# A change to a kernel

A Trainium2 kernel in raw Bass. Each change is traced through the code before it is run; then its result is given, and at the end why.

## The inputs

From the reference program:

~~~python
kernel_name = 'mk_gnn_ffn_d1_gnn_r64_75e456'
~~~

The reference program's inputs, by name, type and shape:

~~~text
x: float32 [10000, 1024]
src: int32 [5000]
dst: int32 [5000]
L0_gnn_rms_w: float32 [1024]
L0_gnn_W_down: float32 [1024, 256]
L0_gnn_Wl: float32 [256, 256]
L0_gnn_Wr: float32 [256, 256]
L0_gnn_att: float32 [4, 64]
L0_gnn_W_up: float32 [256, 1024]
L0_ffn_expert_tokens: float32 [8, 1024]
L0_ffn_W1: float32 [8, 1024, 64]
L0_ffn_b1: float32 [8, 64]
L0_ffn_W2: float32 [8, 64, 64]
L0_ffn_b2: float32 [8, 64]
L0_ffn_W3: float32 [8, 64, 1024]
L0_ffn_b3: float32 [8, 1024]
~~~

## The kernel

This version passes the check below. Parts that the changes do not touch are left out, as marked.

~~~python
from contextlib import ExitStack
import concourse.bass as bass
from concourse import mybir
N, D = 10000, 1024
E = 5000
HID, H = 256, 4
HD = HID // H
NE, EH = 8, 64
P, J = 125, 4
G = P * J
NG = N // G
KD = D // 128
KH = HID // 128
MF = NE * EH // 128
HALF = 512
# ... lines 16 to 18 left out
TD = 4
CB = 4
NB = NC // CB
SPLIT = 112
LN_EPS, RMS_EPS = 1e-5, 1e-6
SLOPE = 0.2
TABLE = N + E // 2
CPG = NC // NG
MAPW = 100
HV = HID + H
FAR = -1.0e38
PAIRS = NE * NE
CAP = 10240
TT = 256
# ... lines 33 to 39 stand in the diff
SENT = 520
F32, F32R, BF16, I32 = mybir.dt.float32, mybir.dt.float32r, mybir.dt.bfloat16, mybir.dt.int32
ALU = mybir.AluOpType
ACT = mybir.ActivationFunctionType
AX = mybir.AxisListType
def wait(engine, sem, value):
    if isinstance(value, int) and value <= 0:
        return
    engine.wait_ge(sem, value)
def build(nc, x, src, dst, rms_w, w_down, wl, wr, att, w_up, tok, w1, b1, w2, b2, w3, b3, out):
    ctx = ExitStack()
    with ctx:
        origin = (nc.sbuf_base + 31) // 32 * 32
        def put(name, shape, dt, at):
            return nc.alloc_sbuf_tensor_at(name, shape, dt, offset=origin + at)
        def run_of(at, *items):
            made = []
            for name, shape, dt in items:
                made.append(put(name, shape, dt, at))
                size = 2 if dt == BF16 else 4
                for n in shape[1:]:
                    size *= n
                at += (size + 31) // 32 * 32
            return (*made, at)
        def sem(name):
            return ctx.enter_context(nc.semaphore(name))
        psum = ctx.enter_context(nc.psum_tensor("psum", [128, 8 * HALF], F32))
        bank = [psum[:, HALF * i:HALF * (i + 1)] for i in range(8)]
# ... lines 68 to 71 left out
        (att_bc, stat, mv, var, rstd, nbias, tok_st, tok_c, s0, sig, neg_half, pos_half, rmsw, tie, pair_mask,
         tri, not_before, ones, base, bcap, summing, m2_hi, m2_lo, from_idx, tok_id, score, rank, sel, slot,
         t_col, dup_mask, dup_rest, scat_idx, row_of_edge, idx_now, row_now, atb) = run_of(
# ... lines 75 to 77 left out
            ("tok_st", [128, KD, 128], F32R), ("tok_c", [128, KD, NE], F32), ("s0", [P, NG, J, NE], F32),
            ("sig", [P, NG, J], F32), ("neg_half", [P, J], F32), ("pos_half", [P, J], F32), ("rmsw", [128, KD], F32),
# ... lines 80 to 82 left out
            ("m2_lo", [128, KH, NE], F32R), ("from_idx", [P, NG, J], I32), ("tok_id", [P, NG, J], I32),
            ("score", [P, J, NE], F32), ("rank", [P, J, NE], F32), ("sel", [P, J, NE], F32),
            ("slot", [P, 2, J], I32), ("t_col", [P, 1], F32), ("dup_mask", [2 * NE, 1], F32),
            ("dup_rest", [2 * NE, 1], F32), ("scat_idx", [P, NC], I32), ("row_of_edge", [P, NC], I32),
            ("idx_now", [P, J], I32), ("row_now", [P, CPG], I32))
        (dst_col, dst_next_col, src_idx, dst_idx, trash, last_of_chunk, eq_last, earlier,
         pe_pair, pexp, flags, through, chunk_flags, at0) = run_of(
            atb,
            ("dst_col", [P + 1, NC], F32), ("dst_next_col", [P, NC], F32), ("src_idx", [P, NC], I32),
            ("dst_idx", [P, NC], I32), ("trash", [P, 1], F32),
            ("last_of_chunk", [NC, 1], F32), ("eq_last", [P, NC], F32), ("earlier", [NC, NC], F32),
            ("pe_pair", [P, 2, H, NC], F32), ("pexp", [P, 2, H, NC], F32), ("flags", [2 * NC, 2, P], F32),
            ("through", [2 * NC, 2, P], F32), ("chunk_flags", [2 * NC, 2, H], F32))
        (beats, ties, onehot, steps, slot_f, edges_end) = run_of(
# ... lines 97 to 107 stand in the diff
            at0,
            ("ident", [128, 128], F32), ("b3_hl", [128, D], F32R), ("sel_t", [128, NE, NE], F32),
            ("b1p", [128, NE, NE], F32), ("b2p", [128, NE, NE], F32), ("b_raw", [128, 2, NE], F32),
            ("tile_tab", [1, 4, NT], I32))
        wup_hi, wup_lo, w1_tab, at2 = run_of(
            at1,
            ("wup_hi", [128, KH, D], F32R), ("wup_lo", [128, KH, D], F32R),
            ("w1_tab", [128, NE, 2, KD, EH], F32R))
        wup_raw = put("wup_raw", [128, KH, D], F32, at1 + KH * D * 4)
        w1_raw = put("w1_raw", [128, NE, 2, KD, EH], F32, at1 + 2 * KH * D * 4)
        xt_hi, xt_lo, _ = run_of(at1, ("xt_hi", [128, KD, TT], F32R), ("xt_lo", [128, KD, TT], F32R))
        w2_tab, at3 = run_of(at2, ("w2_tab", [128, SLOTS, 2 * EH], F32R))
        w2_raw = put("w2_raw", [128, SLOTS, 2 * EH], F32, at2)
        (ax, axn, axt_hi, axt_lo, ht_hi, ht_lo, trow, wd_hi, wd_lo, wlr_hi, wlr_lo, a_end) = run_of(
            at2,
            ("ax", [P, 2, J * D], F32), ("axn", [P, 2, J, D], F32),
# ... lines 124 to 126 left out
            ("wd_hi", [128, KD, HID], F32R), ("wd_lo", [128, KD, HID], F32R),
            ("wlr_hi", [128, KH, 2 * HID], F32R), ("wlr_lo", [128, KH, 2 * HID], F32R))
        wd_raw = put("wd_raw", [128, KD, HID], F32, a_end - 2 * KH * 2 * HID * 4 - KD * HID * 4)
        wlr_raw = put("wlr_raw", [128, KH, 2 * HID], F32, a_end - KH * 2 * HID * 4)
        (idx_rows, idx_f, tok_rows, b3_raw, b3_hi, b3_lo, own_rows, sc_t, sentinel, before_raw, ones_raw,
         rest_raw, bcap_i, p_i, setup_end) = run_of(
            at1,
            ("idx_rows", [2 * NC, 3, P + 1], I32), ("idx_f", [2 * NC, 3, P + 1], F32), ("tok_rows", [NE, D], F32),
            ("b3_raw", [2 * NE, D], F32), ("b3_hi", [2 * NE, D], F32R), ("b3_lo", [2 * NE, D], F32),
# ... lines 136 to 139 left out
        xls, xld, dst_row, at4 = run_of(
            at2, ("xls", [P + 1, NC, HV], F32), ("xld", [P, NC, HID], F32), ("dst_row", [P + 1, E], I32))
        td, msg, at5 = run_of(
            at4, ("td", [P, TD, CG, 2 * HID], F32), ("msg", [P, 2, 2, CG, HID], F32))
        zmat, _ = run_of(at5, ("zmat", [P, NC, NC], F32))
        wup_t, b_end = run_of(at5, ("wup_t", [128, KD, HID], F32))
        max_t, seg, tips, tip_row, carried, carried_t, _ = run_of(
            at4, ("max_t", [2 * NC, 2, P], F32), ("seg", [2 * NC, 2, 2, P], F32), ("tips", [2 * NC, 2, 2], F32),
            ("tip_row", [H, 3, 2 * NC], F32), ("carried", [H, 2, 2 * NC + 1], F32), ("carried_t", [2 * NC, 2, H], F32))
        (smat, tot, rden, lsb, carry, _) = run_of(
            at4,
            ("smat", [P + 1, 2, CB, P], F32), ("tot", [P, CB, H], F32),
            ("rden", [P, CB, H], F32), ("lsb", [NC, HV], F32), ("carry", [NC, HV], F32))
        (cx1, cx2, agg, aggt_hi, aggt_lo, c_end) = run_of(
            at3,
            ("cx1", [P, J, ROW], F32), ("cx2", [P, J, ROW], F32), ("agg", [P, 2, J, HID], F32),
# ... lines 156 to 165 stand in the diff
        assert origin + max(a_end, b_end, r_end) <= nc.sbuf_usable_end, (a_end, b_end, r_end, nc.sbuf_usable_end - origin)
        consts = sem("consts")
        raw_idx, raw_small, raw_wa, raw_wlr, raw_wc = (
            sem("raw_idx"), sem("raw_small"), sem("raw_wa"), sem("raw_wlr"), sem("raw_wc"))
        raw_dst_row, raw_w2 = sem("raw_dst_row"), sem("raw_w2")
        setup_v, setup_t, setup_p = sem("setup_v"), sem("setup_t"), sem("setup_p")
        first_loaded = [sem(f"first_loaded{j}") for j in range(J)]
        ax_loaded = [sem("ax_loaded0"), sem("ax_loaded1")]
        a_bn, a_aggr, a_var, a_rstd, a_nb = sem("a_bn"), sem("a_aggr"), sem("a_var"), sem("a_rstd"), sem("a_nb")
        a_xn, a_tp, a_hi, a_lo, a_mm = sem("a_xn"), sem("a_tp"), sem("a_hi"), sem("a_lo"), sem("a_mm")
        a_hhi, a_hlo, a_lr = sem("a_hhi"), sem("a_hlo"), sem("a_lr")
        a_ev_s, a_ev_v = sem("a_ev_s"), sem("a_ev_v")
        t_stored = [sem("t_stored0"), sem("t_stored1")]
        gathered = [sem(f"gathered{t}") for t in range(TD)]
# ... lines 180 to 197 left out
        list_put = [sem("list_put0"), sem("list_put1")]
        cleared = sem("cleared")
        c_atp, c_ahi, c_alo, c_scm, c_up, c_upv = (
            sem("c_atp"), sem("c_ahi"), sem("c_alo"), sem("c_scm"), sem("c_up"), sem("c_upv"))
        c_bn, c_aggr, c_var, c_rstd, c_nb = sem("c_bn"), sem("c_aggr"), sem("c_var"), sem("c_rstd"), sem("c_nb")
        c_score, c_route, c_oh = sem("c_score"), sem("c_route"), sem("c_oh")
        c_rk1, c_prod, c_rk2, c_slot = sem("c_rk1"), sem("c_prod"), sem("c_rk2"), sem("c_slot")
        w2_hi, w2_lo = sem("w2_hi"), sem("w2_lo")
        turns = sem("turns")
        r_col, r_row, r_tab = sem("r_col"), sem("r_row"), sem("r_tab")
        idx_loaded = [sem(f"idx_loaded{b}") for b in range(2)]
        r_clear = sem("r_clear")
        rows_in = [sem(f"rows_in{b}") for b in range(NR)]
        rows_out = [sem(f"rows_out{b}") for b in range(NR)]
# ... lines 212 to 220 stand in the diff
        t_g = table[0:N, :].rearrange("(g p j) d -> g p (j d)", p=P, j=J)
        t_half = table[:, :].rearrange("n (a d) -> (n a) d", a=2)
        t_edge = t_half[2 * N:2 * N + E, :].rearrange("(p c) d -> p c d", p=P)
        T_A, S_A, H_A, X_A = bank[0:3], bank[3], bank[4:6], bank[6:8]
        BANK_A = [0, 1, 2, 0, 1, 2, 0, 1]
        BACK_A = [1, 1, 4, 2, 2, 2, 2, 2]
        UP, T_C, SC, RK = bank[0:4], bank[4:6], bank[6], bank[7]
        T_R, H1, H2, Y = bank[0:2], bank[2], bank[3], bank[4:8]
        ranks = RK[0:P, 0:J * PAIRS].rearrange("p (j b) -> p j b", j=J)
        x1_g = rows_x1[:, :].rearrange("(g p j) d -> g p (j d)", p=P, j=J)
        def w2_part(t, a):
            return st_w2[EH * a:EH * (a + 1), t % 2, :, EH * a:EH * (a + 1)]
        S0 = 3
        def messages(par):
            return psum[0:P, 2 * CG * HID * par:2 * CG * HID * (par + 1)].rearrange(
                "p (k c d) -> p k c d", k=2, c=CG)
        WP0, WPIECES = 4, 2 * KH + KD
        def weight_piece(n):
            if n < 2 * KH:
                k, cols = n // 2, slice(HALF * (n % 2), HALF * (n % 2 + 1))
# ... lines 241 to 262 left out
        def _(sp):
# ... lines 264 to 268 left out
            for j in range(J):
                for rows in (slice(0, SPLIT), slice(SPLIT, P)):
                    sp.dma_start(ax[rows, 0, D * j:D * (j + 1)], x_g[0, rows, D * j:D * (j + 1)]
# ... lines 272 to 292 left out
            for n, rows in enumerate((b1, b2)):
                for a in range(2):
                    sp.dma_start(b_raw[EH * a:EH * (a + 1), n, :], rows.rearrange("e h -> h e"),
# ... lines 296 to 311 left out
            for k in range(KD):
# ... lines 313 to 318 left out
            def load_cx(g):
                for rows in (slice(0, SPLIT), slice(SPLIT, P)):
                    sp.dma_start(cx[g % 3][rows, :, 0:D],
                                 x_g[g, rows, :].rearrange("p (j d) -> p j d", j=J)).then_inc(cx_loaded[g % 3], 16)
# ... lines 323 to 337 left out
            def store_x1(g):
# ... lines 339 to 342 left out
                for rows in (slice(0, SPLIT), slice(SPLIT, P)):
                    sp.dma_start(x1_g[g, rows, :], cx[b][rows, :, :].rearrange("p j d -> p (j d)")
# ... lines 345 to 354 left out
            def load_list(t):
                off = sp.value_load(tile_tab[0:1, 0, t:t + 1], min_val=0, max_val=(PAIRS + 1) * CAP - TT)
                if t >= NI:
                    sp.wait_ge(rows_out[(t - NI) % NR], 32 * ((t - NI) // NR + 1))
                wait(sp, idx_loaded[t % 2], 16 * (t // 2))
                sp.dma_start(idx_in[:, t % NI, :],
                             lists[bass.ds(off, TT), :].rearrange("(p s) a -> p (s a)", s=NS)
                             ).then_inc(idx_loaded[t % 2], 16)
            def upper_w2(t):
                slot = sp.value_load(tile_tab[0:1, 2, t:t + 1], min_val=0, max_val=SLOTS - 1)
                wait(sp, r_h2, t - 1)
                wait(sp, w2_up, 16 * t)
                sp.dma_start(w2_part(t, 1).bitcast(F32),
                             w2_tab[EH:2 * EH, bass.ds(slot, 1), :].rearrange("p a (v k) -> p (a v) k", v=2).bitcast(F32)
                             ).then_inc(w2_up, 16)
            def load_w3(t):
# ... lines 371 to 377 stand in the diff
            sp.wait_ge(r_tab, 1)
            for par in range(2):
                sp.wait_ge(list_put[par], 16 * J * (NG // 2))
            for t in range(AHEAD):
                load_list(t)
            for b in range(3):
                sp.wait_ge(x1_put[b], 32 * ((NG - b + 2) // 3))
            load_w3(0)
            load_w3(1)
            sp.wait_ge(w2_lo, 1)
            sp.wait_ge(cleared, 3)
            upper_w2(0)
            load_w3(2)
            load_list(AHEAD)
            load_list(AHEAD + 1)
            for t in range(NT):
                if t + 1 < NT:
                    upper_w2(t + 1)
                if t + N3 < NT:
                    load_w3(t + N3)
                if t + AHEAD + 2 < NT:
                    load_list(t + AHEAD + 2)
            for b in range(NR):
                sp.wait_ge(rows_out[b], 32 * ((NT - b + NR - 1) // NR))
        @block.gpsimd
        def _(pool):
            pool.memset(idx_rows[:, :, :], -1)
            pool.memset(tok_st[:, :, :].bitcast(F32), 0.0)
            pool.memset(ident[:, :], 0.0).then_inc(consts, 1)
            pool.wait_ge(consts, 1)
            pool.affine_select(out=ident[:, :], in_=ident[:, :], compare_op=ALU.not_equal, fill=1.0, base=0,
                               pattern=[[-1, 128]], channel_multiplier=1).then_inc(consts, 1)
            pool.memset(neg_half[:, :], -0.5).then_inc(setup_p, 1)
            pool.memset(pos_half[:, :], 0.5)
            pool.iota(own_rows[:, :], [[2, N // MAPW]], base=0, channel_multiplier=2 * N // MAPW)
            pool.iota(row_of_edge[:, :], [[1, NC]], base=2 * N, channel_multiplier=NC)
# ... lines 414 to 468 left out
            pool.tensor_tensor(wlr_lo[:, :, :], wlr_raw[:, :, :], wlr_hi[:, :, :].bitcast(F32), ALU.subtract
# ... lines 470 to 498 left out
            def rstd_c(g):
                pool.wait_ge(c_var, g + 1)
                pool.tensor_tensor(cx[g % 3][:, :, D], var[:, g % 2, :], neg_half[:, :], ALU.pow
# ... lines 502 to 510 left out
            def lower_w2_table():
                pool.wait_ge(w2_hi, 1)
                pool.tensor_tensor(w2_tab[:, :, EH:2 * EH], w2_raw[:, :, EH:2 * EH], w2_tab[:, :, 0:EH].bitcast(F32),
                                   ALU.subtract).then_inc(w2_lo, 1)
# ... lines 515 to 530 left out
            def clear_rows(t):
                pool.memset(xb[:, t % NX, :, D:D + 2], 0.0).then_inc(r_clear, 1)
            def take_rows(t):
                b = t % NR
                if t >= NX:
                    pool.wait_ge(rows_out[(t - NX) % NR], 32 * ((t - NX) // NR + 1))
                wait(pool, rows_in[b], 32 * (t // NR))
                pool.wait_ge(idx_loaded[t % 2], 16 * (t // 2 + 1))
                if t < NOLD:
                    pool.wait_ge(r_clear, t + 1)
                elif t < NX:
                    pool.wait_ge(cleared, 4)
                else:
                    pool.wait_ge(r_clear, NOLD + t - NX + 1)
                for s in range(NS):
                    pool.indirect_dma_start(
# ... lines 547 to 556 stand in the diff
                if t + NX < NT:
                    clear_rows(t + NX)
                wait(pool, rows_out[b], 32 * (t // NR))
                for s in range(NS):
                    pool.indirect_dma_start(
                        out=out[:, :],
                        out_offset=bass.IndirectOffsetOnAxis(ap=idx_in[:, t % NI, s:s + 1], axis=0),
                        in_=xb[:, t % NX, s, 0:D], in_offset=None, bounds_check=N - 1, oob_is_err=False
                    ).then_inc(rows_out[b], 16)
            for b in range(3):
                pool.wait_ge(x1_put[b], 32 * ((NG - b + 2) // 3))
            for t in range(NOLD):
# ... lines 569 to 582 stand in the diff
        @block.scalar
        def _(act):
            def norm(g, par, j):
                act.wait_ge(a_nb, g + 1)
                wait(act, a_tp, KD * (g - 1))
                act.activation(axn[:, par, j, :], ax[:, par, D * j:D * (j + 1)], ACT.Identity,
                               bias=nbias[:, par, j:j + 1], scale=rstd[:, par, j:j + 1]).then_inc(a_xn, 1)
            def high(g, k):
                t = KD * g + k
                act.wait_ge(a_tp, t + 1)
                wait(act, a_mm, t - 3)
                act.activation(axt_hi[:, k % 4, :], T_A[BANK_A[k]][:, 0:G], ACT.Copy).then_inc(a_hi, 1)
            def body(g, par):
                norms = {5: (0,), 6: (1,), 7: (2, 3)} if isinstance(g, int) and g == 0 else {j + 2: (j,) for j in range(J)}
                for k in range(2, KD):
# ... lines 598 to 603 left out
                for m in range(KH):
                    act.wait_ge(a_mm, KD * (g + 1))
                    wait(act, a_lr, J * (g - 1))
                    act.activation(ht_hi[:, par, m, :], H_A[m][:, 0:G], ACT.Copy).then_inc(a_hhi, 1)
                act.wait_ge(a_sc, g + 1)
                wait(act, a_sct, g)
                act.activation(sc_t[:, :], S_A[:, 0:G], ACT.Copy).then_inc(a_scp, 1)
# ... lines 611 to 617 left out
            def empty_lr(g, par, j):
                act.wait_ge(a_lr, J * g + j + 1)
                wait(act, t_stored[par], 16 * (g - par))
                act.activation(trow[:, par, 2 * HID * j:2 * HID * (j + 1)], X_A[0][0:P, :],
                               ACT.Copy).then_inc(a_ev_s, 1)
# ... lines 623 to 628 left out
            tok_t = X_A[1][:, 0:KD * NE].rearrange("p (k e) -> p k e", e=NE)
            act.activation(tok_c[:, :, :], tok_t, ACT.Copy)
            act.activation(tok_st[:, :, 0:NE], tok_t, ACT.Copy).then_inc(tok_split, 1)
# ... lines 632 to 636 left out
            act.activation(wlr_hi[:, :, :], wlr_raw[:, :, :], ACT.Copy).then_inc(wlr_split, 1)
            pairs(act, body, 2)
            store_table(NG - 2, 0)
            for half in range(2):
# ... lines 641 to 644 left out
                for rows in (slice(0, SPLIT), slice(SPLIT, P)):
                    act.dma_start(t_g[NG - 1, rows, columns], trow[rows, 1, columns]).then_inc(t_stored[1], 16)
            def split_piece(b):
                if b == WP0:
                    act.wait_ge(raw_wc, 16 * (1 + KD))
                hi, _, raw = weight_piece(b - WP0)
                act.activation(hi, raw, ACT.Copy).then_inc(b_split_s, 1)
            def body_b(b, t):
                if 0 <= b - WP0 < WPIECES:
                    split_piece(b)
                if b == WP0:
                    for n in range(4):
                        act.wait_ge(wupt_tp, n + 1)
                        act.activation(wup_t[:, 2 * n:2 * n + 2, :].rearrange("p k h -> p (k h)"), bank[4 + n], ACT.Copy
                                       ).then_inc(wupt_cp, 1)
                wait_gathered(act, b, t)
                act.activation(xld[:, bass.ds(CG * b, CG), :], td[:, t, :, 0:HID], ACT.Copy).then_inc(b_xld, 1)
                act.wait_ge(b_sum, b + 1)
                wait(act, b_red, 2 * (b - 1))
                act.activation(msg[:, t % 2, :, :, :], messages(t % 2), ACT.Copy, scale=SLOPE).then_inc(b_slope, 1)
# ... lines 665 to 668 left out
            with act.Fori(0, NB) as b:
                for q in range(CB):
                    for h in range(H):
                        piece = xld[:, bass.ds(CB * b + q, 1), HD * h:HD * (h + 1)].rearrange("p c d -> p (c d)")
                        last = act.activation(piece, piece, ACT.Copy,
                                              scale=pexp[:, 1, h, bass.ds(CB * b + q, 1)])
                last.then_inc(b_self, 1)
            def split_agg(g):
                for m in range(KH):
                    act.wait_ge(c_atp, KH * g + m + 1)
                    wait(act, c_up, 8 * (g - 1))
                    act.activation(aggt_hi[:, g % 2, m, :], T_C[m][:, 0:G], ACT.Copy).then_inc(c_ahi, 1)
            split_agg(0)
            for g in range(NG):
                if g + 1 < NG:
                    split_agg(g + 1)
                if g == S0:
                    act.wait_ge(raw_w2, 16 * 2)
                    act.activation(w2_tab[:, :, 0:EH], w2_raw[:, :, EH:2 * EH], ACT.Copy).then_inc(w2_hi, 1)
            def norm_r(t):
                b = t % NX
                act.wait_ge(rows_in[t % NR], 32 * (t // NR + 1))
                wait(act, r_tp, 4 * t)
                for s in range(NS):
                    act.activation(xn[s][:, :], xb[:, b, s, 0:D], ACT.Identity, bias=xb[:, b, s, D + 1:D + 2],
                                   scale=xb[:, b, s, D:D + 1]).then_inc(r_xn, 1)
            def high_r(t, q):
                act.wait_ge(r_tp, 4 * t + q + 1)
                wait(act, r_h1, 4 * (t - 1) + q + 1)
                act.activation(xt_hi[:, 2 * q:2 * q + 2, :].rearrange("p k n -> p (k n)"), T_R[q % 2], ACT.Copy
                               ).then_inc(r_hi, 1)
            def gelu_1(t, pair):
                act.wait_ge(r_h1, 4 * (t + 1))
                wait(act, r_h1lo, t)
                act.activation(gl1[:, :], H1[:, 0:TT], ACT.Gelu, bias=b1_of(pair)).then_inc(r_g1, 1)
                act.wait_ge(r_g1, t + 1)
                wait(act, r_h2, t)
# ... lines 706 to 716 stand in the diff
                return b2p[:, :, :].rearrange("p i j -> p (i j)")[:, bass.ds(pair, 1)]
            def choose(t, pair):
                wait(act, r_y, 4 * (t - 1))
                act.activation(sel_st[:, t % 2, :],
                               sel_t[:, :, :].rearrange("p i j -> p (i j)")[:, bass.ds(pair, 1)].broadcast_to([128, 128]),
# ... lines 722 to 735 stand in the diff
            for t in range(NT):
                high_r(t, 2)
                high_r(t, 3)
                if t + 1 < NT:
                    norm_r(t + 1)
                pair = pair_of(t)
                gelu_1(t, pair)
                if t + 1 < NT:
                    high_r(t + 1, 0)
# ... lines 745 to 752 stand in the diff
                j, n = piece // 2, piece % 2
                dve.bn_stats(stat[:, j, 6 * n:6 * n + 6],
                             src_tile[:, HALF * n:HALF * (n + 1)]).then_inc(done, 1)
            def moments(g, par, bn_sem, aggr_sem, var_sem, scale, shift):
                dve.wait_ge(bn_sem, 8 * (g + 1))
                dve.sem_inc(turns, 1)
                for j in range(J):
                    last = dve.bn_aggr(mv[:, par, j, :], stat[:, j, :])
                last.then_inc(aggr_sem, 1)
                dve.wait_ge(aggr_sem, g + 1)
                dve.tensor_scalar(var[:, par, :], mv[:, par, :, 1], scale, shift, ALU.mult, ALU.add
                                  ).then_inc(var_sem, 1)
            def bias_of(g, par, rstd_sem, nb_sem):
                dve.wait_ge(rstd_sem, g + 1)
# ... lines 767 to 771 left out
            def bn_a(g, par, piece):
# ... lines 773 to 778 left out
                bn(g, par, piece, ax[:, par, D * (piece // 2):D * (piece // 2 + 1)], a_bn)
# ... lines 780 to 786 left out
            dve.tensor_tensor(tok_st[:, :, NE:2 * NE], X_A[1][:, 0:KD * NE].rearrange("p (k e) -> p k e", e=NE),
                              tok_st[:, :, 0:NE].bitcast(F32), ALU.subtract).then_inc(tok_split, 1)
            def low(g, k):
                dve.wait_ge(a_hi, KD * g + k + 1)
                dve.tensor_tensor(axt_lo[:, k % 4, :], T_A[BANK_A[k]][:, 0:G], axt_hi[:, k % 4, :].bitcast(F32),
                                  ALU.subtract).then_inc(a_lo, 1)
            dve.wait_ge(raw_wa, 16 * 2)
            for k in range(KD):
                dve.tensor_scalar(wd_hi[:, k, :], wd_raw[:, k, :], rmsw[:, k:k + 1], None, ALU.mult
                                  ).then_inc(wd_split, 1)
            for k in range(KD):
                dve.wait_ge(wd_split, k + 1)
                last = dve.scalar_tensor_tensor(wd_lo[:, k, :], wd_raw[:, k, :], rmsw[:, k:k + 1],
                                                wd_hi[:, k, :].bitcast(F32), ALU.mult, ALU.subtract)
# ... lines 801 to 827 left out
            def late_setup(k):
# ... lines 829 to 847 left out
                elif k == 5:
                    dve.wait_ge(setup_v, 10)
                    dve.tensor_tensor(b3_lo[:, :], b3_raw[:, :], b3_hi[:, :].bitcast(F32), ALU.subtract
# ... lines 851 to 876 left out
            def body(g, par):
                at_start = isinstance(g, int) and g == 0
                for k in range(2, KD):
# ... lines 880 to 899 left out
                for m in range(KH):
                    dve.wait_ge(a_hhi, KH * g + m + 1)
                    dve.tensor_tensor(ht_lo[:, par, m, :], H_A[m][:, 0:G],
                                      ht_hi[:, par, m, :].bitcast(F32), ALU.subtract).then_inc(a_hlo, 1)
# ... lines 904 to 922 left out
            def split_low(b):
# ... lines 924 to 927 left out
                dve.tensor_tensor(lo, raw, hi.bitcast(F32), ALU.subtract).then_inc(w1_split_v, 1)
            def routing_weights():
                dve.wait_ge(m2_mm, 1)
                product = bank[4][:, 0:KH * NE].rearrange("p (m e) -> p m e", m=KH)
                dve.tensor_copy(m2_hi[:, :, :], product).then_inc(m2_split, 1)
                dve.wait_ge(m2_split, 1)
                dve.tensor_tensor(m2_lo[:, :, :], product, m2_hi[:, :, :].bitcast(F32), ALU.subtract
                                  ).then_inc(m2_split, 1)
            def sum_scores(b, t):
                if 0 <= b - WP0 < WPIECES:
                    split_low(b)
                if b == WP0 - 1:
                    dve.wait_ge(tok_tp, 2)
                    dve.scalar_tensor_tensor(tok_c[:, :, :], bank[4][:, 0:NE].unsqueeze(1).broadcast_to([128, KD, NE]),
                                             -1.0 / D, tok_c[:, :, :], ALU.mult, ALU.add).then_inc(tok_centred, 1)
# ... lines 943 to 949 left out
                rows = msg[:, par, :, :, :].rearrange("p k c d -> p (k c) d")
                dve.tensor_tensor(rows, rows, att_bc[:, :].unsqueeze(1).broadcast_to([P, 2 * CG, HID]),
# ... lines 952 to 1005 left out
            for kind in range(2):
                dve.wait_ge(b_back, 2)
                dve.tensor_tensor(pe_pair[:, kind, :, :], pe_pair[:, kind, :, :],
                                  bank[2][0:P, 0:H * NC].rearrange("p (h c) -> p h c", h=H),
                                  ALU.subtract).then_inc(b_max, 1)
            dve.wait_ge(b_exp, 1)
            dve.tensor_copy(xls[0:P, :, HID:HV], pexp[:, 0, :, :].rearrange("p h c -> p c h"))
            def weigh(b):
                rows = xls[0:P, bass.ds(CB * b, CB), 0:HID].rearrange("p c (h d) -> p c h d", h=H)
                dve.tensor_tensor(rows, rows,
# ... lines 1016 to 1031 left out
            def finish(b, par):
                sums = psum[0:P, 4 * HALF * par:4 * HALF * (par + 1)].rearrange("p (q n) -> p q n", q=CB)
                own = pexp[:, 1, :, bass.ds(CB * b, CB)].rearrange("p h c -> p c h")
                rows = xld[:, bass.ds(CB * b, CB), :]
                by_head = rows.rearrange("p q (h d) -> p q h d", h=H)
# ... lines 1037 to 1040 left out
                dve.tensor_tensor(rows, sums[:, :, 0:HID], rows, ALU.add).then_inc(b_den, 1)
# ... lines 1042 to 1060 left out
            dve.memset(cx[0][:, :, D + 2:ROW], 0.0)
            dve.wait_ge(cleared, 1)
            dve.memset(cx[1][:, :, D + 2:ROW], 0.0)
            dve.memset(cx[2][:, :, D + 2:ROW], 0.0).then_inc(cleared, 1)
            def low_agg(g, m):
                dve.wait_ge(c_ahi, KH * g + m + 1)
                dve.tensor_tensor(aggt_lo[:, g % 2, m, :], T_C[m][:, 0:G], aggt_hi[:, g % 2, m, :].bitcast(F32),
                                  ALU.subtract).then_inc(c_alo, 1)
            def residual(g, u):
# ... lines 1070 to 1073 left out
                piece = cx[g % 3][:, j, HALF * n:HALF * (n + 1)]
# ... lines 1075 to 1080 left out
            def bias_c(g):
                dve.wait_ge(c_rstd, g + 1)
                dve.scalar_tensor_tensor(cx[g % 3][:, :, D + 1], mv[:, g % 2, :, 0], -1.0, cx[g % 3][:, :, D],
# ... lines 1084 to 1177 left out
            dve.tensor_tensor(count, ranks[:, 0, :], bcap[:, :], ALU.subtract).then_inc(r_col, 1)
            dve.wait_ge(r_col, 1)
            dve.tensor_scalar(tiles_of.bitcast(I32), count, float(TT - 1), None, ALU.add).then_inc(r_col, 1)
# ... lines 1181 to 1203 left out
            dve.tensor_scalar(col[:, 3:4], col[:, 3:4], float(CAP // TT - 1), float(TT), ALU.min, ALU.mult)
            dve.tensor_copy(col[:, 5:6], where[:, 1:2].bitcast(I32))
            dve.tensor_copy(col[:, 8:9], where[:, 2:3].bitcast(I32)).then_inc(r_col, 1)
            dve.wait_ge(r_col, 10)
            dve.tensor_tensor(col[:, 4:5], col[:, 2:3], col[:, 3:4], ALU.add)
            dve.tensor_scalar(col[:, 6:7], col[:, 8:9], -1.0, None, ALU.add).then_inc(r_col, 1)
            dve.wait_ge(r_row, 1)
            dve.tensor_copy(tile_tab[:, :, :], SC[0:1, 0:4 * 128].rearrange("a (q t) -> a q t", q=4)[:, :, 0:NT]
                            ).then_inc(r_tab, 1)
            def low_r(t, q):
                dve.wait_ge(r_hi, 4 * t + q + 1)
                dve.tensor_tensor(xt_lo[:, 2 * q:2 * q + 2, :].rearrange("p k n -> p (k n)"), T_R[q % 2],
                                  xt_hi[:, 2 * q:2 * q + 2, :].rearrange("p k n -> p (k n)").bitcast(F32),
                                  ALU.subtract).then_inc(r_lo, 1)
            def low_1(t):
# ... lines 1219 to 1229 stand in the diff
                piece = xb[:, t % NX, s, HALF * n:HALF * (n + 1)]
                dve.scalar_tensor_tensor(piece, Y[u], 0.5, piece, ALU.mult, ALU.add).then_inc(r_res, 1)
            def first_of(t):
                return dve.value_load(tile_tab[0:1, 1, t:t + 1], min_val=0, max_val=SLOTS - 1)
            def second_of(t):
                return dve.value_load(tile_tab[0:1, 2, t:t + 1], min_val=0, max_val=SLOTS - 1)
            def stage_w1(t, a, e):
                wait(dve, r_h1, 4 * (t - 1))
                dve.tensor_copy(
                    st_w1[:, t % 2, :, :, EH * a:EH * (a + 1)].rearrange("p v k h -> p (v k) h"),
                    w1_tab[:, bass.ds(e + a, 1), :, :, :].rearrange("p e v k h -> p (e v k) h")).then_inc(r_w1, 1)
            def lower_w2(t, e):
                wait(dve, r_h2, t - 1)
                dve.tensor_copy(w2_part(t, 0),
                                w2_tab[0:EH, bass.ds(e, 1), :].rearrange("p a (v k) -> p (a v) k", v=2)
                                ).then_inc(r_w2, 1)
            for b in range(3):
                dve.wait_ge(x1_put[b], 32 * ((NG - b + 2) // 3))
            dve.memset(st_w2[:, :, :, :].bitcast(F32), 0.0).then_inc(cleared, 1)
            dve.memset(xb[:, NOLD:NX, :, :], 0.0).then_inc(cleared, 1)
# ... lines 1250 to 1258 left out
            for t in range(NT):
                more = t + 1 < NT
                low_r(t, 2)
                low_r(t, 3)
                if more:
                    e = first_of(t + 1)
                    stage_w1(t + 1, 0, e)
                    stage_w1(t + 1, 1, second_of(t + 1))
                low_1(t)
                if t >= 1:
                    result(t - 1, 0)
                    result(t - 1, 1)
                if more:
# ... lines 1272 to 1278 stand in the diff
            for u in range(4):
                result(NT - 1, u)
        @block.tensor
        def _(pe):
            def product(out_ap, left, right, start, stop):
                pe.matmul(out_ap, left[0], right[0], start=start, stop=False, skip_group_check=True)
                pe.matmul(out_ap, left[0], right[1], start=False, stop=False, skip_group_check=True)
                return pe.matmul(out_ap, left[1], right[0], start=False, stop=stop, skip_group_check=True)
            def small_setup():
                pe.wait_ge(setup_v, 3)
                for n in range(3):
                    last = pe.transpose(X_A[0][0:P + 1, NC * n:NC * (n + 1)], idx_f[0:NC, n, :], ident[0:NC, 0:NC])
                last.then_inc(setup_t, 1)
            def turn(g, par, k):
                t = KD * g + k
# ... lines 1294 to 1300 left out
            def score_products(g, k):
                for n, right in enumerate((axt_hi, axt_lo)):
                    last = pe.matmul(S_A[:, 0:G], tok_st[:, k, :], right[:, k % 4, :], start=k == 0 and n == 0,
                                     stop=k == KD - 1 and n == 1, skip_group_check=True)
                if k == KD - 1:
                    last.then_inc(a_sc, 1)
            def score_sums(g):
# ... lines 1308 to 1310 left out
                for j in range(J):
                    last = pe.matmul(S_A[0:P, NE * j:NE * (j + 1)], sc_t[:, P * j:P * (j + 1)], summing[:, :],
                                     start=True, stop=True, skip_group_check=True)
                last.then_inc(a_sct, 1)
            def left_right(g, par, j):
# ... lines 1316 to 1321 left out
                for m in range(KH):
                    rows = slice(P * j, P * (j + 1))
                    last = product(X_A[j % 2][0:P, :], (ht_hi[:, par, m, rows], ht_lo[:, par, m, rows]),
                                   (wlr_hi[:, m, :], wlr_lo[:, m, :]), m == 0, m == KH - 1)
                last.then_inc(a_lr, 1)
            def body(g, par):
                for k in range(KD):
                    if k + 2 < KD:
                        turn(g, par, k + 2)
                    pe.wait_ge(a_lo, KD * g + k + 1)
# ... lines 1332 to 1338 left out
                    for m in range(KH):
                        cols = slice(128 * m, 128 * (m + 1))
                        last = product(H_A[m][:, 0:G], (wd_hi[:, k, cols], wd_lo[:, k, cols]),
                                       (axt_hi[:, k % 4, :], axt_lo[:, k % 4, :]), k == 0, k == KD - 1)
# ... lines 1343 to 1354 left out
            for k in range(KD):
# ... lines 1356 to 1364 left out
            def token_sums():
                pe.wait_ge(a_hhi, KH * NG)
                pe.wait_ge(a_hlo, KH * NG)
                for k in range(KD):
                    last = pe.matmul(bank[4][:, 0:NE], ones[:, :].bitcast(F32), tok_c[:, k, :], start=k == 0,
                                     stop=k == KD - 1, skip_group_check=True)
                last.then_inc(tok_tp, 1)
            def turn_up():
                pe.wait_ge(tok_centred, 1)
                pe.wait_ge(raw_wc, 16 * (1 + KD))
# ... lines 1375 to 1382 left out
            def routing_weights():
                pe.wait_ge(wupt_cp, 4)
                for m in range(KH):
                    for k in range(KD):
                        last = pe.matmul(bank[4][:, NE * m:NE * (m + 1)], wup_t[:, k, 128 * m:128 * (m + 1)],
                                         tok_c[:, k, :], start=k == 0, stop=k == KD - 1, skip_group_check=True)
                last.then_inc(m2_mm, 1)
            def add_rows(b, t):
# ... lines 1391 to 1399 left out
                for kind in range(2):
                    for n, rows in enumerate((ahead[kind], td[:, t, :, HID:2 * HID])):
                        last = pe.matmul(bank[2 * (t % 2) + kind][0:P, :], ident[0:P, 0:P], rows,
                                         start=n == 0, stop=n == 1, skip_group_check=True)
# ... lines 1404 to 1424 left out
            for c in range(NC):
                pe.wait_ge(b_v, c // CB + 1)
                last = pe.matmul(bank[3][0:NC, 0:HV], zmat[:, c, :], xls[0:P, c, :], start=c == 0,
                                 stop=c == NC - 1, skip_group_check=True)
            last.then_inc(b_l, 1)
            pe.wait_ge(b_lsb, 1)
            pe.matmul(bank[4][0:NC, 0:HV], earlier[:, :], lsb[:, :], start=True, stop=True,
                      skip_group_check=True).then_inc(b_l, 1)
            def segment_sums(b, par):
                pe.wait_ge(b_sb, b + 1)
                wait(pe, b_out, b - 1)
                for q in range(CB):
                    last = pe.matmul(bank[4 * par + q][0:P, 0:HV], smat[:, par, q, :],
                                     xls[:, bass.ds(CB * b + q, 1), :].rearrange("p c d -> p (c d)"),
                                     start=True, stop=True, skip_group_check=True)
# ... lines 1440 to 1454 left out
            def scores(g):
                pe.wait_ge(c_alo, KH * (g + 1))
                wait(pe, c_score, g)
                for j in range(J):
                    rows = slice(P * j, P * (j + 1))
                    for m in range(KH):
                        last = product(SC[0:P, NE * j:NE * (j + 1)],
                                       (aggt_hi[:, g % 2, m, rows], aggt_lo[:, g % 2, m, rows]),
                                       (m2_hi[:, m, :], m2_lo[:, m, :]), m == 0, m == KH - 1)
                last.then_inc(c_scm, 1)
            def up(g, u):
                wait(pe, c_upv, 8 * g + u - 3)
                j, n = u // 2, u % 2
                for m in range(KH):
                    rows, cols = slice(P * j, P * (j + 1)), slice(HALF * n, HALF * (n + 1))
                    last = product(UP[u % 4][0:P, :], (aggt_hi[:, g % 2, m, rows], aggt_lo[:, g % 2, m, rows]),
                                   (wup_hi[:, m, cols], wup_lo[:, m, cols]), m == 0, m == KH - 1)
                last.then_inc(c_up, 1)
            def count(columns, weights, j, g):
                width = columns.stop - columns.start
                return pe.matmul(ranks[:, columns, :], weights[0:P, 0:P],
                                 onehot[:, g % 2, j:j + 1, :].broadcast_to([P, width, PAIRS]),
                                 start=False, stop=False, skip_group_check=True)
            def ranks_in(g):
                pe.wait_ge(c_oh, g + 1)
                pe.matmul(ranks, tri[:, 0:P], onehot[:, g % 2, :, :], start=False, stop=False, skip_group_check=True)
# ... lines 1481 to 1483 left out
            def ranks_past(g):
                pe.wait_ge(c_prod, 2 * g + 1)
                pe.matmul(ranks, not_before[:, 0:P], onehot[:, g % 2, :, :], start=False, stop=False,
                          skip_group_check=True)
# ... lines 1488 to 1492 left out
            pe.matmul(ranks, ones[0:P, 0:P], base[:, :].unsqueeze(1).broadcast_to([P, J, PAIRS]), start=True, stop=False,
                      skip_group_check=True)
# ... lines 1495 to 1517 left out
            def turn_r(t, q):
# ... lines 1519 to 1521 left out
                for k in range(2):
                    for s in range(NS):
                        last = pe.transpose(T_R[q % 2][:, TT * k + 128 * s:TT * k + 128 * (s + 1)],
                                            xn[s][:, 128 * (2 * q + k):128 * (2 * q + k + 1)], ident[:, :])
                last.then_inc(r_tp, 1)
            def hidden1(t, q):
                pe.wait_ge(r_lo, 4 * t + q + 1)
                if q == 0:
                    pe.wait_ge(r_w1, 2 * (t + 1))
                    wait(pe, r_g1, t)
                for k in (2 * q, 2 * q + 1):
                    last = product(H1[:, 0:TT], (st_w1[:, t % 2, 0, k, :], st_w1[:, t % 2, 1, k, :]),
                                   (xt_hi[:, k, :], xt_lo[:, k, :]), k == 0, k == KD - 1)
                last.then_inc(r_h1, 1)
            def hidden2(t):
                pe.wait_ge(r_w2, t + 1)
                pe.wait_ge(w2_up, 16 * (t + 1))
                wait(pe, r_g2, t)
                pe.wait_ge(r_h1lo, t + 1)
                weights = st_w2[:, t % 2, 0, :], st_w2[:, t % 2, 1, :]
                product(H2[:, 0:TT], weights, (h1_hi[:, :], h1_lo[:, :]), True, True).then_inc(r_h2, 1)
            def down(t, u):
# ... lines 1544 to 1559 stand in the diff
                turn_r(t, 2)
                hidden1(t, 0)
                turn_r(t, 3)
                hidden1(t, 1)
                hidden1(t, 2)
                hidden1(t, 3)
                if t >= 1:
                    down(t - 1, 0)
                    down(t - 1, 1)
                if t + 1 < NT:
                    turn_r(t + 1, 0)
                    turn_r(t + 1, 1)
                hidden2(t)
                if t >= 1:
                    down(t - 1, 2)
                    down(t - 1, 3)
            for u in range(4):
                down(NT - 1, u)
_INS = ["x", "src", "dst", "L0_gnn_rms_w", "L0_gnn_W_down", "L0_gnn_Wl", "L0_gnn_Wr", "L0_gnn_att", "L0_gnn_W_up",
        "L0_ffn_expert_tokens", "L0_ffn_W1", "L0_ffn_b1", "L0_ffn_W2", "L0_ffn_b2", "L0_ffn_W3", "L0_ffn_b3"]
def kernel(**inputs):
# ... lines 1581 to 1589 left out
    args.append(nc.dram_tensor("out_0", (N, D), F32, kind="ExternalOutput").ap())
# ... lines 1591 to 1593 left out
~~~

## The check

Each version is built for the chip and then run in the instruction-level simulator with its race detector on. The run must end, and the outputs must be finite and agree with the reference within bounds. A version can fail by a data race, a semaphore race, a deadlock, NaN or inf, wrong values, a read of memory that it has not written, or a refusal by the build. The simulator fills memory that was never written with NaN and refuses most reads of bytes that still belong to an earlier tile.

## Change 1, to the kernel above

~~~diff
--- before.py
+++ after.py
@@ -33,7 +33,7 @@
 NS = TT // 128
 NT = (N + NE * (NE - 1) // 2 * (TT - 1)) // TT
 NX, NI, AHEAD = 8, 16, 5
-NOLD, NR, N3 = 4, 4, 3
+NOLD, NR, N3 = 4, 4, 4
 ROW = D + 8
 SLOTS = NE - 1
 LAST_PAIR = (NE - 2) * NE + NE - 1
@@ -97,11 +97,10 @@
             atb,
             ("beats", [P, J, NE, NE], F32), ("ties", [P, J, NE, NE], F32), ("onehot", [P, 2, J, PAIRS], F32R),
             ("steps", [P, J, PAIRS], F32), ("slot_f", [P, J], F32))
-        (gl1, h1_hi, h1_lo, gl2, h2_hi, h2_lo, sel_st, routed_end) = run_of(
+        (gl1, h1_hi, h1_lo, gl2, sel_st, routed_end) = run_of(
             0,
             ("gl1", [128, TT], F32), ("h1_hi", [128, TT], F32R), ("h1_lo", [128, TT], F32R),
-            ("gl2", [128, TT], F32), ("h2_hi", [128, 2, TT], F32R), ("h2_lo", [128, 2, TT], F32R),
-            ("sel_st", [128, 2, 128], F32R))
+            ("gl2", [128, 2, TT], F32), ("sel_st", [128, 2, 128], F32R))
         xn1, xn_end = run_of(routed_end, ("xn1", [128, D], F32))
         idx_in = put("idx_in", [128, NI, NS], I32, edges_end)
         (ident, b3_hl, sel_t, b1p, b2p, b_raw, tile_tab, at1) = run_of(
@@ -156,10 +155,10 @@
             ("aggt_hi", [128, 2, KH, G], F32R), ("aggt_lo", [128, 2, KH, G], F32R))
         at_cx0 = (nc.sbuf_usable_end - origin - J * ROW * 4) // 32 * 32
         cx = [put("cx0", [P, J, ROW], F32, at_cx0), cx1, cx2]
-        xb, xn0, w3_raw, st_w1, st_w2, st_w3, r_end = run_of(
+        xb, xn0, w3_raw, st_w1, st_w2, r_end = run_of(
             at3,
             ("xb", [128, NX, NS, ROW], F32), ("xn0", [128, D], F32), ("w3_raw", [128, N3, D], F32),
-            ("st_w1", [128, 2, 2, KD, 128], F32R), ("st_w2", [128, 2, 2, 128], F32R), ("st_w3", [128, N3, 2, D], F32R))
+            ("st_w1", [128, 2, 2, KD, 128], F32R), ("st_w2", [128, 2, 2, 128], F32R))
         tail = put("tail", [128, NOLD * NS * ROW], F32, at3)
         xn = [xn0, xn1]
         assert c_end <= at_cx0 and edges_end + NI * NS * 4 <= at0 and xn_end <= at0, (c_end, at_cx0, edges_end, xn_end, at0)
@@ -212,9 +211,8 @@
         r_xn, r_tp, r_hi, r_lo, r_h1, r_g1, r_h1hi, r_h1lo = (
             sem("r_xn"), sem("r_tp"), sem("r_hi"), sem("r_lo"), sem("r_h1"), sem("r_g1"), sem("r_h1hi"),
             sem("r_h1lo"))
-        r_h2, r_g2, r_h2hi, r_h2lo, r_y, r_res = (
-            sem("r_h2"), sem("r_g2"), sem("r_h2hi"), sem("r_h2lo"), sem("r_y"), sem("r_res"))
-        r_w1, r_w2, r_w3hi, r_w3lo, r_sel = sem("r_w1"), sem("r_w2"), sem("r_w3hi"), sem("r_w3lo"), sem("r_sel")
+        r_h2, r_g2, r_y, r_res = sem("r_h2"), sem("r_g2"), sem("r_y"), sem("r_res")
+        r_w1, r_w2, r_sel = sem("r_w1"), sem("r_w2"), sem("r_sel")
         w2_up, w3_in = sem("w2_up"), sem("w3_in")
         x_g = x.rearrange("(g p j) d -> g p (j d)", p=P, j=J)
         out_g = out.rearrange("(g p j) d -> g p (j d)", p=P, j=J)
@@ -371,7 +369,7 @@
                 for a in range(2):
                     slot = sp.value_load(tile_tab[0:1, 1 + a, t:t + 1], min_val=0, max_val=SLOTS - 1)
                     if a == 0:
-                        wait(sp, r_w3lo, t - N3 + 1)
+                        wait(sp, r_y, 4 * (t - N3 + 1))
                         wait(sp, w3_in, 32 * t)
                     sp.dma_start(w3_raw[EH * a:EH * (a + 1), t % N3, :],
                                  w3[bass.ds(slot + a, 1), :, :].rearrange("e h n -> (e h) n")).then_inc(w3_in, 16)
@@ -547,10 +545,6 @@
                         out=xb[:, t % NX, s, :], out_offset=None, in_=rows_x1[:, :],
                         in_offset=bass.IndirectOffsetOnAxis(ap=idx_in[:, t % NI, s:s + 1], axis=0),
                         bounds_check=N - 1, oob_is_err=False).then_inc(rows_in[b], 16)
-            def lower_w3(t):
-                pool.wait_ge(r_w3hi, t + 1)
-                pool.tensor_tensor(st_w3[:, t % N3, 1, :], w3_raw[:, t % N3, :], st_w3[:, t % N3, 0, :].bitcast(F32),
-                                   ALU.subtract).then_inc(r_w3lo, 1)
             def put_rows(t):
                 b = t % NR
                 pool.wait_ge(r_res, 4 * (t + 1))
@@ -569,14 +563,11 @@
                 clear_rows(t)
             take_rows(0)
             take_rows(1)
-            lower_w3(0)
             for t in range(2, AHEAD):
                 take_rows(t)
             for t in range(NT):
                 if t + AHEAD < NT:
                     take_rows(t + AHEAD)
-                if t >= 1:
-                    lower_w3(t)
                 if t >= 1:
                     put_rows(t - 1)
             put_rows(NT - 1)
@@ -706,11 +697,8 @@
                 act.activation(h1_hi[:, :], gl1[:, :], ACT.Copy).then_inc(r_h1hi, 1)
             def gelu_2(t, pair):
                 act.wait_ge(r_h2, t + 1)
-                wait(act, r_h2lo, t)
-                act.activation(gl2[:, :], H2[:, 0:TT], ACT.Gelu, bias=b2_of(pair)).then_inc(r_g2, 1)
-                act.wait_ge(r_g2, t + 1)
                 wait(act, r_y, 4 * (t - 1))
-                act.activation(h2_hi[:, t % 2, :], gl2[:, :], ACT.Copy).then_inc(r_h2hi, 1)
+                act.activation(gl2[:, t % 2, :], H2[:, 0:TT], ACT.Gelu, bias=b2_of(pair)).then_inc(r_g2, 1)
             def b1_of(pair):
                 return b1p[:, :, :].rearrange("p i j -> p (i j)")[:, bass.ds(pair, 1)]
             def b2_of(pair):
@@ -722,14 +710,9 @@
                                ACT.Copy).then_inc(r_sel, 1)
             def pair_of(t):
                 return act.value_load(tile_tab[0:1, 3, t:t + 1], min_val=0, max_val=PAIRS - 1)
-            def upper_w3(t):
-                act.wait_ge(w3_in, 32 * (t + 1))
-                wait(act, r_y, 4 * (t - N3 + 1))
-                act.activation(st_w3[:, t % N3, 0, :], w3_raw[:, t % N3, :], ACT.Copy).then_inc(r_w3hi, 1)
             act.wait_ge(r_tab, 1)
             for b in range(3):
                 act.wait_ge(x1_put[b], 32 * ((NG - b + 2) // 3))
-            upper_w3(0)
             norm_r(0)
             high_r(0, 0)
             high_r(0, 1)
@@ -745,8 +728,6 @@
                     high_r(t + 1, 1)
                 gelu_2(t, pair)
                 choose(t, pair)
-                if t + 1 < NT:
-                    upper_w3(t + 1)
         @block.vector
         def _(dve):
             def bn(g, par, piece, src_tile, done):
@@ -1219,11 +1200,6 @@
                 dve.wait_ge(r_h1hi, t + 1)
                 wait(dve, r_h2, t)
                 dve.tensor_tensor(h1_lo[:, :], gl1[:, :], h1_hi[:, :].bitcast(F32), ALU.subtract).then_inc(r_h1lo, 1)
-            def low_2(t):
-                dve.wait_ge(r_h2hi, t + 1)
-                wait(dve, r_y, 4 * (t - 1))
-                dve.tensor_tensor(h2_lo[:, t % 2, :], gl2[:, :], h2_hi[:, t % 2, :].bitcast(F32), ALU.subtract
-                                  ).then_inc(r_h2lo, 1)
             def result(t, u):
                 s, n = u // 2, u % 2
                 dve.wait_ge(r_y, 4 * t + u + 1)
@@ -1272,7 +1248,6 @@
                     lower_w2(t + 1, e)
                     low_r(t + 1, 0)
                     low_r(t + 1, 1)
-                low_2(t)
                 if t >= 1:
                     result(t - 1, 2)
                     result(t - 1, 3)
@@ -1544,16 +1519,14 @@
                 s, n = u // 2, u % 2
                 if u == 0:
                     pe.wait_ge(r_sel, t + 1)
-                    pe.wait_ge(r_w3hi, t + 1)
-                    pe.wait_ge(r_w3lo, t + 1)
-                    pe.wait_ge(r_h2lo, t + 1)
+                    pe.wait_ge(w3_in, 32 * (t + 1))
+                    pe.wait_ge(r_g2, t + 1)
                 wait(pe, r_res, 4 * (t - 1) + u + 1)
                 rows = slice(128 * s, 128 * (s + 1))
                 pe.matmul(Y[u], sel_st[:, t % 2, :], b3_hl[:, HALF * n:HALF * (n + 1)], start=True, stop=False,
                           skip_group_check=True)
-                product(Y[u], (h2_hi[:, t % 2, rows], h2_lo[:, t % 2, rows]),
-                        (st_w3[:, t % N3, 0, HALF * n:HALF * (n + 1)], st_w3[:, t % N3, 1, HALF * n:HALF * (n + 1)]),
-                        False, True).then_inc(r_y, 1)
+                pe.matmul(Y[u], gl2[:, t % 2, rows], w3_raw[:, t % N3, HALF * n:HALF * (n + 1)], start=False, stop=True,
+                          skip_group_check=True).then_inc(r_y, 1)
             turn_r(0, 0)
             turn_r(0, 1)
             for t in range(NT):
~~~

### Trace

**Step 1. The hunks.**
- `N3` goes from 3 to 4. It sizes `w3_raw`, indexes `t % N3` and sets the load distance in SP's loop.
- `h2_hi`, `h2_lo` go; `gl2` becomes `[128, 2, TT]`. `sel_st` and `xn1` move down.
- `st_w3` goes; `w3_raw` grows by one slot.
- Semaphores `r_h2hi`, `r_h2lo`, `r_w3hi`, `r_w3lo` go.
- `load_w3` waits on `r_y` in place of `r_w3lo`.
- Pool: `lower_w3` and its calls go.
- Scalar: `gelu_2` writes `gl2[:, t % 2, :]` once; `upper_w3` and its calls go.
- Vector: `low_2` and its call go.
- Tensor: `down` waits on `w3_in` and `r_g2`, then runs one F32 matmul after the bias matmul, in banks `Y`, 4 to 7.

**Step 2. Removed names.** Do any waits remain on the four deleted semaphores? The printed users were `load_w3`, `lower_w3`, `gelu_2`, `upper_w3`, `low_2` and `down`, all rewritten or deleted. The other printed waits name semaphores that stay, such as `r_h2`, `r_g2`, `r_y`, `r_h1lo`, `r_sel`. No orphan is printed.

**Step 3. Space.** `st_w3` held 3·2·1024·4 = 24576 bytes per partition. `w3_raw` grows by 4096. `r_end` drops by 20480. The block at offset 0 is now 1024·3 + 2048 + 1024 = 6144 bytes against 9216 before. Both checked ends shrink, so the assert is not threatened.

`xn1` now spans 6144 to 10240, and `norm_r(0)` writes it early. Which setup buffers share those bytes lies partly in lines left out. The scalar queue first waits on `r_tab` and all `x1_put` counts, so table building and the last x1 stores are finished by then. Whether some other reader remains cannot be settled from the printed lines.

**Step 4. `gl2` hazards.** Is `gl2[:, t % 2]` overwritten while the PE reads it? `down(t-2)` reads that slot, and its four matmuls bring `r_y` to 4·(t-1). The write is behind `wait(act, r_y, 4 * (t - 1))`: for t = 2 that is 4, for t = 65 it is 256. Closed. The read at `down(t)` waits `r_g2` at t + 1, which the Gelu itself raises.

Bank H2: `hidden2(t)` waits `r_g2` at t, so the Gelu of t-1 has read it out. That line is unchanged and still suffices, because only the Gelu reads H2.

**Step 5. Operands.** `gl2[:, t % 2, rows]` is `[128, 128]` F32 and the moving operand is `[128, 512]` F32, one bank of output, within the 512-column limit of the Trainium skill's tensor engine page. Both are in SBUF and both F32, as in the passing `pe.matmul(bank[3][0:NC, 0:HV], zmat..., xls...)`. The bias matmul opens with `start=True` and the second adds with `start=False`; the bits set by the first make the second accumulate, as the PSUM page states. The result is h2 times w3 plus bias, with finer operands than the split. No value fault appears here.

**Step 6. `w3_raw` overwrite.** Slot `t % 4` was last read by `down(t-4)`, which ends at `r_y` = 4·(t-3). The new wait `wait(sp, r_y, 4 * (t - N3 + 1))` gives exactly 4·(t-3). Hazard closed by that line.

**Step 7. Who loads each tile?** NT is (10000 + 28·255) // 256 = 17140 // 256 = 66. The calls on SP, all printed after `sp.wait_ge(r_tab, 1)`:
- `load_w3(0)`, `load_w3(1)`, then `load_w3(2)` after `upper_w2(0)`;
- in the loop, `if t + N3 < NT: load_w3(t + N3)`.

With N3 = 3 the loop began at tile 3, so the prologue of three fitted. With N3 = 4 the trip t = 0 calls `load_w3(4)`, t = 1 calls `load_w3(5)`. Does any line call `load_w3(3)`? The prologue has three literal calls and the loop starts at 4. Nothing printed in this stretch of SP does, and the stretch is complete from `r_tab` to the final `rows_out` waits. Tile 3 is never loaded.

**Step 8. What happens at `load_w3(4)`.** Each `load_w3` raises `w3_in` twice by 16, so 32 per tile. By hand:
- `load_w3(0)`: waits 0 and 0, both skipped; `w3_in` reaches 32.
- `load_w3(1)`: `r_y` argument 4·(-2), skipped; `w3_in` at 32, met; reaches 64.
- `load_w3(2)`: `w3_in` at 64, met; reaches 96.
- loop t = 0: `upper_w2(1)` issues first, bringing `w2_up` to 32. Its wait `r_h2` at 0 is skipped and `w2_up` at 16 is met.
- `load_w3(4)`: `wait(sp, r_y, 4)` can be met by `down(0)`, which needs `w3_in` 32, `r_sel` 1 and `r_g2` 1, none of which depends on SP's later work. Then `wait(sp, w3_in, 32 * 4)` asks for 128.

Only SP increments `w3_in`, and only inside `load_w3`. Its value stays at 96. SP stands at this wait for ever.

**Step 9. Does anything release it?** No other engine adds to `w3_in`. Behind the stalled wait sit `load_list(7)`, `upper_w2(2)` and all later loads. The PE runs `hidden2(1)` with `w2_up` 32, then at trip 2 stops at `hidden2(2)`, which needs `w2_up` = 48. `r_h2` stays at 2, so scalar stops in `gelu_2(2)`. `rows_out` never reaches its totals. Every engine ends in a wait, on every schedule.

**Step 10. Anything met sooner?** Tiles 0 and 1 read `w3_raw` slots 0 and 1, loaded and waited for with 32 and 64; each load waits for all earlier increments, so the count cannot be met by a later load's parts. Slot 3, never written, would be read by `down(3)`, but that needs `w3_in` = 128 and is never reached. So no NaN read comes before the stall.

**Step 11. Weighing.** The buffer rotation, banks and operands hold. The prologue kept three loads while the loop's distance became four, so `load_w3(4)` waits for an increment that no instruction gives. This is certain on every schedule. The unseen layout under `xn1` is only a possibility. The forecast is a hang.

Verdict before the run: it deadlocks (chance of passing: 3 in 100).

### Result

The version deadlocked.

~~~text
DeadlockException: Deadlock detected!
simulate(): machine quiescent with 9 timeline(s) still parked — deadlock:
  Core 0: SP waits for an instruction of its own.
  The program has branches, so an instruction said to be still to come may never run.
  Core 0: SP is stuck at I-25820 (FusedRegOps, just before kernel.py:374): w3_in (Sem250) is 96 and must be >= 128. SP I-703 (DMACopy, kernel.py:374) would add 16, but comes 1 instruction after this wait, on the same engine; 123 more instructions would add to it.
  Core 0: DVE is stuck at I-13620 (TensorScalarPtr, kernel.py:1207): r_y (Sem244) is 6 and must be >= 7. PE I-21165 (Matmult, kernel.py:1528) would add 1, but comes 5 instructions after I-21159, where PE is stuck; 257 more instructions would add to it.
  Core 0: ACT is stuck at I-8161 (EventSemaphore, just before kernel.py:701): r_h2 (Sem242) is 2 and must be >= 3. PE I-21162 (Matmult, kernel.py:1261) would add 1, but comes 3 instructions after I-21159, where PE is stuck; 63 more instructions would add to it.
  Core 0: PE is stuck at I-21159 (EventSemaphore, just before kernel.py:1259): w2_up (Sem249) is 32 and must be >= 48. SP I-752 (DMACopy, kernel.py:365) would add 16, but comes 17 instructions after I-25820, where SP is stuck; 63 more instructions would add to it.
  Core 0: PL is stuck at I-5871 (EventSemaphore, just before kernel.py:544): idx
~~~

## Trying a fix

Steps 7 and 8 found this fault: SP is stuck with `w3_in` at 96 where 128 is needed, because no line loads tile 3. The repair supplies `load_w3(3)` ahead of the loop. That keeps `N3` at 4, which setting it back would not.

~~~diff
--- before.py
+++ after.py
@@ -387,4 +387,5 @@
             upper_w2(0)
             load_w3(2)
+            load_w3(3)
             load_list(AHEAD)
             load_list(AHEAD + 1)
~~~

`load_w3(3)` skips its `r_y` wait, needs `w3_in` at 96 and raises it to 128, so `load_w3(4)` needs only `down(0)`. That work sits in PE trip 1 and needs `w2_up` at 32, which `upper_w2(1)` gives first. Later trips keep the same order. The remaining risk is what the hang hid: the moved `xn1`, whose old neighbours are partly unseen, and the F32 products. Both look sound, so a pass is likely. Chance of passing: 91 in 100.

The patched version passed the check.

The run confirms that with tile 3 loaded the whole change passes in the simulator; the patched version was not run on a chip. The patch cures the fault: it supplies the missing load and its increments, keeps four slots and gives up no part of the change. The prologue stays literal, so another `N3` would need another edit; deriving its calls from `N3` would mend that. The `xn1` placement was judged with lines left out, and no run tested that hunk alone.

## Why change 1 failed

The rule comes from the code and the message: a wait cannot be met by increments that its own engine issues later. Before the change the three literal loads matched `N3` = 3, so the loop's first load followed the last prologue load without a gap. A chip would be harmed too (not run): the Trainium skill's page on hangs lists unsatisfiable semaphore waits as a cause.

The trace in hindsight. The forecast was right, and by the real cause. Step 7 decided it, by asking which call loads tile 3, and step 8 turned the gap into a count. Step 9's stops for PE and ACT match the message.

One detail of step 8 is false: for `load_w3(0)` the `r_y` argument is 4·(0 - 4 + 1) = -12, not 0; `wait` skips it either way, so nothing after it changes. Step 11 says too widely that no instruction gives the missing increment: the message lists SP copies that would add to `w3_in`, but they come behind the wait on SP itself, as steps 8 and 9 have it.

Step 3 left open what shares the bytes under the moved `xn1`, because lines were left out. The patched version keeps that placement, so its run supports it in the simulator only. The same holds for the F32 operands of step 5.

To carry over. When a prefetch depth constant is changed, list by hand the tiles that the literal prologue and the first loop trip load, and check that none is skipped or loaded twice. After a skipped tile, a wait that counts every earlier load and stands on the loading engine ahead of its next load cannot be met, and without such a wait the consumer could read a slot that was not loaded for its tile.
